# A change to a kernel

A Trainium2 kernel in Tile for eight cores. Each change is traced through the code before it is run; then its result is given, and at the end why.

## The inputs

From the reference program:

~~~python
kernel_name = 'mk_adaln_d1_jaxref_r4_d3448b'
~~~

The reference program's inputs, by name, type and shape, before any split over the cores:

~~~text
L0_attn_x: bfloat16 [2, 4096, 256]
L0_attn_f_in_proj: bfloat16 [1024, 256]
L0_attn_f_conv_w: bfloat16 [512, 1, 4]
L0_attn_f_conv_b: bfloat16 [512]
L0_attn_f_x_proj: bfloat16 [96, 512]
L0_attn_f_dt_w: bfloat16 [512, 64]
L0_attn_f_dt_b: bfloat16 [512]
L0_attn_f_A_log: bfloat16 [512, 16]
L0_attn_f_D: bfloat16 [512]
L0_attn_f_out_proj: bfloat16 [256, 512]
L0_attn_b_in_proj: bfloat16 [1024, 256]
L0_attn_b_conv_w: bfloat16 [512, 1, 4]
L0_attn_b_conv_b: bfloat16 [512]
L0_attn_b_x_proj: bfloat16 [96, 512]
L0_attn_b_dt_w: bfloat16 [512, 64]
L0_attn_b_dt_b: bfloat16 [512]
L0_attn_b_A_log: bfloat16 [512, 16]
L0_attn_b_D: bfloat16 [512]
L0_attn_b_out_proj: bfloat16 [256, 512]
L0_attn_ln_g: bfloat16 [256]
L0_attn_ln_b: bfloat16 [256]
L0_ffn_w1_w: bfloat16 [1024, 256]
L0_ffn_w1_s: bfloat16 [1024]
L0_ffn_w2_w: bfloat16 [1024, 256]
L0_ffn_w2_s: bfloat16 [1024]
L0_ffn_h1_w: bfloat16 [1024, 1024]
L0_ffn_h1_s: bfloat16 [1024]
L0_ffn_h2_w: bfloat16 [1024, 1024]
L0_ffn_h2_s: bfloat16 [1024]
L0_ffn_w3_w: bfloat16 [256, 1024]
L0_ffn_w3_s: bfloat16 [256]
L0_c: bfloat16 [2, 256]
L0_wmod: bfloat16 [256, 1536]
~~~

## The kernel

This version passes the check below.

~~~python
from concourse import mybir
import concourse.bass as bass
from concourse.kernels.custom_comms.mesh import tile_mesh_allgather_device, tile_mesh_alltoall_device
F = mybir.dt.float32
BF = mybir.dt.bfloat16
ACT = mybir.ActivationFunctionType
ALU = mybir.AluOpType
ALLC = ("core_a", "core_b", "hbm")
GROUPS = [list(range(8))]
EPS = 1e-5
NCH = 8
T = 512
def input_shard_spec():
    s = {
        "L0_attn_x": ("core_a", None, None),
        "L0_c": ("core_a", None),
        "L0_ffn_w3_w": (None, ALLC),
    }
    for n in ("w1", "w2", "h1", "h2"):
        s[f"L0_ffn_{n}_w"] = (ALLC, None)
        s[f"L0_ffn_{n}_s"] = (ALLC,)
    return s
def kernel(tc, ins, outs):
    nc = tc.nc
    V, S, G, PE, SP = nc.vector, nc.scalar, nc.gpsimd, nc.tensor, nc.sync
    ins = {k: v[(slice(None),) * len(v.shape)] for k, v in ins.items()}
    out = outs[0]
    x_in = ins["L0_attn_x"][0].rearrange("(n p) m -> n p m", p=128)
    pid_sp = SP.partition_id()
    dir_sp = (pid_sp // 2) % 2
    half_sp = pid_sp % 2
    k_sp = pid_sp % 4
    pid_v = V.partition_id()
    dir_v = (pid_v // 2) % 2
    pid_a = S.partition_id()
    dir_a = (pid_a // 2) % 2
    base_a = (pid_a // 4) * 4
    from contextlib import ExitStack
    es = ExitStack()
    with es:
        pool = lambda name, bufs, **k: es.enter_context(tc.tile_pool(name=name, bufs=bufs, **k))
        cst = pool("cst", 1)
        dram = pool("dram", 1, space=bass.MemoryType.DRAM)
        dramr = pool("dramr", 2, space=bass.MemoryType.DRAM)
        w1 = pool("w1", 1)
        w2 = pool("w2", 2)
        w3 = pool("w3", 3)
        wa = pool("wa", 4)
        psd = pool("psd", 2, space=bass.MemoryType.PSUM)
        psy = pool("psy", 1, space=bass.MemoryType.PSUM)
        psg = pool("psg", 2, space=bass.MemoryType.PSUM)
        def gbank(name="pg"):
            return psg.tile([128, 512], F, name=name, tag="pg")
        xin = {}
        def load_x(c):
            xt = w2.tile([128, 4, 256], BF, name="xt")
            for k in range(4):
                ti = 4 * c + k
                SP.dma_start(out=xt[:, k, :], in_=x_in[bass.ds(dir_sp * (31 - 2 * ti) + ti, 1)].rearrange("n p m -> (n p) m"))
            xin[c] = xt
        load_x(0)
        def staged(name, shape):
            d = dram.tile([2] + shape, BF, name=f"st_{name}")
            for i, p in enumerate(("f", "b")):
                (SP if i == 0 else S).dma_start(out=d[i], in_=ins[f"L0_attn_{p}_{name}"])
            return d
        st_ip = staged("in_proj", [1024, 256])
        st_cw = staged("conv_w", [512, 1, 4])
        st_cb = staged("conv_b", [512])
        st_xp = staged("x_proj", [96, 512])
        st_dw = staged("dt_w", [512, 64])
        st_db = staged("dt_b", [512])
        st_al = staged("A_log", [512, 16])
        st_D = staged("D", [512])
        st_op = staged("out_proj", [256, 512])
        cT = cst.tile([128, 2], BF, name="cT")
        SP.dma_start(out=cT[:], in_=ins["L0_c"].rearrange("o (b p) -> p (o b)", p=128))
        wmod = cst.tile([128, 2, 1536], BF, name="wmod")
        S.dma_start(out=wmod[:], in_=ins["L0_wmod"].rearrange("(b p) e -> p b e", p=128))
        I = cst.tile([128, 128], BF, name="I")
        IJ = cst.tile([128, 2, 128], BF, name="IJ")
        P = cst.tile([128, 128], BF, name="P")
        mask = cst.tile([128, 32], BF, name="mask")
        G.memset(IJ[:], 1.0)
        G.affine_select(out=IJ[:, 0, :], in_=IJ[:, 0, :], compare_op=ALU.is_equal, fill=0.0, base=0, pattern=[[-1, 128]], channel_multiplier=1)
        G.affine_select(out=IJ[:, 1, :], in_=IJ[:, 1, :], compare_op=ALU.is_equal, fill=0.0, base=-127, pattern=[[1, 128]], channel_multiplier=1)
        V.tensor_copy(I[:], IJ[:, 0, :])
        V.tensor_copy(P[:], IJ[:, bass.ds(dir_v, 1), :].rearrange("p a b -> p (a b)"))
        J = IJ[:, 1, :]
        V.tensor_reduce(out=mask[:], in_=IJ[:, 0, :].rearrange("p (q j) -> p j q", q=4), op=ALU.max, axis=mybir.AxisListType.X)
        ipx = w3.tile([128, 4, 256], BF, name="ipx", tag="h")
        ipz = w3.tile([128, 2, 256], BF, name="ipz", tag="hc")
        ipd = st_ip[bass.ds(dir_sp, 1)].rearrange("a (h p) m -> (a p) h m", p=128)
        own = half_sp * 2
        oth = 2 - half_sp * 2
        SP.dma_start(out=ipx[:, 0:2, :], in_=ipd[:, bass.ds(own, 2), :])
        SP.dma_start(out=ipx[:, 2:4, :], in_=ipd[:, bass.ds(oth, 2), :])
        SP.dma_start(out=ipz[:], in_=ipd[:, bass.ds(own + 4, 2), :])
        cw = cst.tile([128, 4, 4], BF, name="cw")
        cwd = st_cw[bass.ds(dir_sp, 1)].rearrange("a (h p) o k -> (a p) h (o k)", p=128)
        SP.dma_start(out=cw[:, 0:2, :], in_=cwd[:, bass.ds(own, 2), :])
        SP.dma_start(out=cw[:, 2:4, :], in_=cwd[:, bass.ds(oth, 2), :])
        cb = cst.tile([128, 4, 1], BF, name="cb")
        cbd = st_cb[bass.ds(dir_sp, 1)].rearrange("a (h p o) -> (a p) h o", p=128, o=1)
        SP.dma_start(out=cb[:, 0:2, :], in_=cbd[:, bass.ds(own, 2), :])
        SP.dma_start(out=cb[:, 2:4, :], in_=cbd[:, bass.ds(oth, 2), :])
        xp = w3.tile([96, 4, 128], BF, name="xp", tag="hc")
        xpd = st_xp[bass.ds(dir_sp, 1)].rearrange("a r (h c) -> (a r) h c", c=128)
        SP.dma_start(out=xp[:, 0:2, :], in_=xpd[:, bass.ds(own, 2), :])
        SP.dma_start(out=xp[:, 2:4, :], in_=xpd[:, bass.ds(oth, 2), :])
        dw = cst.tile([128, 2, 64], BF, name="dw")
        SP.dma_start(out=dw[:], in_=st_dw[bass.ds(dir_sp, 1)].rearrange("a (h p) r -> (a p) h r", p=128)[:, bass.ds(own, 2), :])
        al = cst.tile([128, 2, 16], BF, name="al")
        SP.dma_start(out=al[:], in_=st_al[bass.ds(dir_sp, 1)].rearrange("a (h p) r -> (a p) h r", p=128)[:, bass.ds(own, 2), :])
        dbD = cst.tile([128, 2, 2, 1], BF, name="dbD")
        for i, d in enumerate((st_db, st_D)):
            SP.dma_start(out=dbD[:, i], in_=d[bass.ds(dir_sp, 1)].rearrange("a (h p o) -> (a p) h o", p=128, o=1)[:, bass.ds(own, 2), :])
        opw = w3.tile([128, 2, 256], BF, name="opw", tag="hc")
        opd = st_op[bass.ds(dir_sp, 1)].rearrange("a (b p) (h c) -> (a p) b h c", p=128, c=256)
        SP.dma_start(out=opw[:].rearrange("p b (o c) -> p b o c", o=1), in_=opd[:, :, bass.ds(half_sp, 1), :])
        csf = cst.tile([128, 2], F, name="csf")
        S.activation(csf[:], cT[:], ACT.Silu)
        csp = cst.tile([128, 3, 2], BF, name="csp")
        r1 = cst.tile([128, 2], F, name="r1")
        r2 = cst.tile([128, 2], F, name="r2")
        V.tensor_copy(csp[:, 0], csf[:])
        V.tensor_sub(r1[:], csf[:], csp[:, 0])
        V.tensor_copy(csp[:, 1], r1[:])
        V.tensor_sub(r2[:], r1[:], csp[:, 1])
        V.tensor_copy(csp[:, 2], r2[:])
        pm = gbank()
        for i, v in enumerate((1, 0, 4, 3)):
            for mb in range(2):
                n = 0
                for part in range(3):
                    for kb in range(2):
                        PE.matmul(pm[:, i * 2 + mb:i * 2 + mb + 1], wmod[:, kb, v * 256 + mb * 128:v * 256 + mb * 128 + 128], csp[:, part, kb:kb + 1], start=(n == 0), stop=(n == 5))
                        n += 1
        modp = cst.tile([128, 4, 2], F, name="modp")
        V.tensor_copy(modp[:].rearrange("p a b -> p (a b)"), pm[:, 0:8])
        V.tensor_scalar_add(modp[:, 0:3:2, :], modp[:, 0:3:2, :], 1.0)
        CA, SA, CB, SB = (lambda mb, i=i: modp[:, i, mb:mb + 1] for i in range(4))
        cwf = cst.tile([128, 16], F, name="cwf")
        V.tensor_copy(cwf[:], cw[:].rearrange("p a b -> p (a b)"))
        cbf = cst.tile([128, 4], F, name="cbf")
        V.tensor_copy(cbf[:], cb[:].rearrange("p a b -> p (a b)"))
        dbDf = cst.tile([128, 2, 2], F, name="dbDf")
        V.tensor_copy(dbDf[:], dbD[:].rearrange("p a b o -> p a (b o)"))
        dg = wa.tile([128, 16, 128], BF, name="dg", tag="a")
        for i in range(16):
            (V if i % 2 == 0 else V).tensor_scalar_mul(dg[:, i, :], I[:], cwf[:, i:i + 1])
        Wt = cst.tile([128, 4, 2, 512], BF, name="Wt")
        for tap in range(4):
            for mb in range(2):
                pw = gbank()
                for g in range(4):
                    PE.matmul(pw[:, g * 128:(g + 1) * 128], ipx[:, g, mb * 128:(mb + 1) * 128], dg[:, g * 4 + tap, :], start=True, stop=True)
                if mb == 0:
                    V.tensor_copy(Wt[:, tap, mb, :], pw[:])
                else:
                    S.copy(Wt[:, tap, mb, :], pw[:])
        Wz = cst.tile([128, 2, 256], BF, name="Wz")
        pw = gbank()
        for mb in range(2):
            for g in range(2):
                PE.matmul(pw[:, mb * 256 + g * 128:mb * 256 + (g + 1) * 128], ipz[:, g, mb * 128:(mb + 1) * 128], I[:], start=True, stop=True)
        V.tensor_copy(Wz[:].rearrange("p a b -> p (a b)"), pw[:])
        xpA = cst.tile([128, 4, 80], BF, name="xpA")
        xpB = cst.tile([128, 4, 16], BF, name="xpB")
        pw = gbank()
        pw4 = pw[:, 0:384].rearrange("p (g c) -> p g c", g=4)
        for g in range(4):
            PE.matmul(pw4[:, g, :], xp[:, g, :], I[0:96, 0:96], start=True, stop=True)
        V.tensor_copy(xpA[:, :, 0:64], pw4[:, :, 0:64])
        V.tensor_copy(xpA[:, :, 64:80], pw4[:, :, 80:96])
        V.tensor_copy(xpB[:], pw4[:, :, 64:80])
        dwT = cst.tile([64, 2, 128], BF, name="dwT")
        pw = gbank()
        for g in range(2):
            PE.matmul(pw[0:64, g * 128:(g + 1) * 128], dw[:, g, :], I[:], start=True, stop=True)
        V.tensor_copy(dwT[:].rearrange("p a b -> p (a b)"), pw[0:64, 0:256])
        opT = cst.tile([128, 2, 256], BF, name="opT")
        pw = gbank()
        for g in range(2):
            for mb in range(2):
                PE.matmul(pw[:, g * 256 + mb * 128:g * 256 + (mb + 1) * 128], opw[:, mb, g * 128:(g + 1) * 128], I[:], start=True, stop=True)
        V.tensor_copy(opT[:].rearrange("p a b -> p (a b)"), pw[:])
        Aneg = cst.tile([128, 32], F, name="Aneg")
        S.activation(Aneg[:], al[:].rearrange("p a b -> p (a b)"), ACT.Exp)
        V.tensor_scalar_mul(Aneg[:], Aneg[:], -1.0)
        dD = cst.tile([128, 2, 128], BF, name="dD")
        for g in range(2):
            V.tensor_scalar_mul(dD[:, g, :], I[:], dbDf[:, 1, g:g + 1])
        nh = cst.tile([128, 4], F, name="nh")
        G.memset(nh[:], -0.5)
        halo = cst.tile([128, 2, 3], BF, name="halo")
        G.memset(halo[:], 0.0)
        hl = cst.tile([128, 2, 16], F, name="hl")
        V.memset(hl[:], 0.0)
        send = cst.tile([128, 8, 256], BF, name="send")
        G.memset(send[:], 0.0)
        wown = cst.tile([128, 22 * 128], BF, name="wown", tag="ev")
        wall = cst.tile([128, 8, 22 * 128], BF, name="wall")
        modb = cst.tile([128, 4, 256], F, name="modb")
        def prep_ffn():
            wn = {}
            for n, cols in (("w1", 256), ("w2", 256), ("h1", 1024), ("h2", 1024)):
                t = (w2 if cols == 1024 else w1).tile([128, cols], BF, name=f"nat_{n}", tag={"w1": "xn2_0", "w2": "xn2_1"}.get(n, "hA"))
                SP.dma_start(out=t[:], in_=ins[f"L0_ffn_{n}_w"])
                s1 = cst.tile([128, 1], BF, name=f"s_{n}")
                SP.dma_start(out=s1[:], in_=ins[f"L0_ffn_{n}_s"].rearrange("(p o) -> p o", o=1))
                s1f = cst.tile([128, 1], F, name=f"sf_{n}")
                V.tensor_copy(s1f[:], s1[:])
                d = cst.tile([128, 128], BF, name=f"d_{n}")
                V.tensor_scalar_mul(d[:], I[:], s1f[:])
                wn[n] = (t, d)
            t3 = cst.tile([128, 2, 128], BF, name="nat_w3")
            SP.dma_start(out=t3[:], in_=ins["L0_ffn_w3_w"].rearrange("(b p) k -> p b k", p=128))
            s3 = cst.tile([128, 2], BF, name="s_w3")
            SP.dma_start(out=s3[:], in_=ins["L0_ffn_w3_s"].rearrange("(b p) -> p b", p=128))
            s3f = cst.tile([128, 2], F, name="sf_w3")
            V.tensor_copy(s3f[:], s3[:])
            d3 = cst.tile([128, 2, 128], BF, name="d_w3")
            for b in range(2):
                V.tensor_scalar_mul(d3[:, b, :], I[:], s3f[:, b:b + 1])
            blocks = []
            for n, nb in (("w1", 2), ("w2", 2), ("h1", 8), ("h2", 8)):
                t, d = wn[n]
                blocks += [(t[:, k * 128:(k + 1) * 128], d[:]) for k in range(nb)]
            blocks += [(t3[:, b, :], d3[:, b, :]) for b in range(2)]
            yield
            for i0 in range(0, 22, 4):
                bl = blocks[i0:i0 + 4]
                pw = gbank()
                for i, (l, r) in enumerate(bl):
                    PE.matmul(pw[:, i * 128:(i + 1) * 128], l, r, start=True, stop=True)
                yield
                S.copy(wown[:, i0 * 128:(i0 + len(bl)) * 128], pw[:, 0:len(bl) * 128])
            tile_mesh_allgather_device(tc, wall[:], wown[:], "R P F -> S P R F", replica_groups=GROUPS)
            yield
            csb = cst.tile([128, 3, 2, 128], BF, name="csb", tag="recv4")
            V.tensor_copy(csb[:], csp[:].unsqueeze(3).broadcast_to([128, 3, 2, 128]))
            lnt = w2.tile([128, 2, 256], BF, name="lnt", tag="th")
            for i, n in enumerate(("ln_g", "ln_b")):
                SP.dma_start(out=lnt[:, i, :], in_=ins[f"L0_attn_{n}"].rearrange("(o m) -> o m", o=1).broadcast_to([128, 256]))
            def bc(v):
                pw = gbank()
                n = 0
                for part in range(3):
                    for kb in range(2):
                        PE.matmul(pw[:, 0:256], csb[:, part, kb, :], wmod[:, kb, v * 256:(v + 1) * 256], start=(n == 0), stop=(n == 5))
                        n += 1
                return pw
            def gate(pw, dst):
                sg = w1.tile([128, 256], F, name="sg", tag="t2")
                ab = w1.tile([128, 256], F, name="ab", tag="x1_0")
                V.tensor_scalar(sg[:], pw[:, 0:256], 0.0, 2.0, ALU.is_ge, ALU.mult)
                V.tensor_scalar_add(sg[:], sg[:], -1.0)
                V.tensor_mul(ab[:], sg[:], pw[:, 0:256])
                V.scalar_tensor_tensor(dst, ab[:], 0.25, sg[:], ALU.max, ALU.mult)
            ga = w1.tile([128, 256], F, name="ga", tag="d2")
            pw = bc(2)
            yield
            gate(pw, ga[:])
            pw = bc(5)
            yield
            gate(pw, modb[:, 3, :])
            yield
            V.tensor_mul(modb[:, 0, :], ga[:], lnt[:, 0, :])
            pw = bc(1)
            yield
            V.scalar_tensor_tensor(modb[:, 1, :], pw[:, 0:256], 1.0, ga[:], ALU.add, ALU.mult)
            pw = bc(0)
            yield
            V.tensor_add(modb[:, 2, :], pw[:, 0:256], lnt[:, 1, :])
            V.tensor_mul(modb[:, 2, :], modb[:, 2, :], ga[:])
            yield
            for r in range(8):
                G.tensor_mul(wall[:, r, 20 * 128:22 * 128], wall[:, r, 20 * 128:22 * 128], modb[:, 3, :])
                yield
        ch = {}
        def rstd(var_ap, n, eps, name):
            ve = w2.tile([128, 4], F, name="ve_" + name)
            V.tensor_scalar_add(ve[:, 0:n], var_ap, eps)
            rs = w2.tile([128, 4], F, name="rs_" + name)
            G.tensor_tensor(rs[:, 0:n], ve[:, 0:n], nh[:, 0:n], ALU.pow)
            return rs
        def norm(c):
            xt = xin.pop(c)
            st = w2.tile([128, 4, 6], F, name="st")
            mv = w2.tile([128, 4, 2], F, name="mv")
            for k in range(4):
                V.bn_stats(st[:, k, :], xt[:, k, :])
                if k == 1:
                    yield
            for k in range(4):
                V.bn_aggr(mv[:, k, :], st[:, k, :])
            rs = rstd(mv[:, :, 1], 4, EPS, "p")
            yield
            xn = xns[c] = w1.tile([128, 4, 256], BF, name="xn")
            for k in range(4):
                V.tensor_scalar(xn[:, k, :], xt[:, k, :], mv[:, k, 0:1], rs[:, k:k + 1], ALU.subtract, ALU.mult)
            if c + 2 < NCH:
                load_x(c + 2)
            yield
        xns = {}
        def prologue(c):
            d = ch[c] = {}
            xn = xns.pop(c)
            hT = w1.tile([128, 2, 3 + T], BF, name="hT")
            pts = []
            for mb in range(2):
                pt = gbank()
                pts.append(pt)
                for k in range(4):
                    PE.matmul(pt[:, k * 128:(k + 1) * 128], xn[:, k, mb * 128:(mb + 1) * 128], P[:], start=True, stop=True)
            yield
            G.tensor_copy(hT[:, :, 0:3], halo[:])
            for mb in range(2):
                S.activation(hT[:, mb, 3:], pts[mb][:], ACT.Identity, bias=SA(mb), scale=CA(mb))
            G.tensor_copy(halo[:], hT[:, :, T:T + 3])
            xz = w2.tile([128, 6, T], BF, name="xz")
            xi, zs = d["xi"], d["zs"] = xz[:, 0:4, :], xz[:, 4:6, :]
            for g0 in range(0, 4, 2):
                pts = []
                for g in range(g0, g0 + 2):
                    pt = gbank()
                    pts.append(pt)
                    n = 0
                    for tap in range(4):
                        for mb in range(2):
                            PE.matmul(pt[:], Wt[:, tap, mb, g * 128:(g + 1) * 128], hT[:, mb, tap:tap + T], start=(n == 0), stop=(n == 7))
                            n += 1
                yield
                for g in range(g0, g0 + 2):
                    S.activation(xz[:, g, :], pts[g - g0][:], ACT.Identity, bias=cbf[:, g:g + 1])
            yield
            pts = []
            for g in range(2):
                pt = gbank()
                pts.append(pt)
                for mb in range(2):
                    PE.matmul(pt[:], Wz[:, mb, g * 128:(g + 1) * 128], hT[:, mb, 3:3 + T], start=(mb == 0), stop=(mb == 1))
            yield
            for g in range(2):
                S.copy(xz[:, 4 + g, :], pts[g][:])
            xzf = xz[:].rearrange("p a b -> p (a b)")
            S.activation(xzf, xzf, ACT.Silu)
            yield
            pt = gbank()
            for g in range(4):
                PE.matmul(pt[0:80, :], xpA[:, g, :], xi[:, g, :], start=(g == 0), stop=(g == 3))
            pt2 = gbank()
            pb = pt2[:, 0:128].rearrange("p (b s) -> p b s", s=16)
            for b in range(8):
                for par in range(2):
                    for g in range(4):
                        PE.matmul(pb[64 * par:64 * par + 64, b, :], xi[:, g, b::8], xpB[:, g, :], start=(g == 0), stop=(g == 3))
            yield
            dcs = w1.tile([80, T], BF, name="dcs")
            S.copy(dcs[:], pt[0:80, :])
            dc = d["dc"] = dramr.tile([16, T], BF, name="dcd")
            SP.dma_start(out=dc[:], in_=dcs[64:80, :])
            BT = w2.tile([128, 8, 8], BF, name="BT")
            pv = pt2[:, 0:128].rearrange("p (b pp r s) -> p b pp r s", b=8, pp=4, r=2)
            for par in range(2):
                V.tensor_copy(BT[64 * par:64 * par + 64].rearrange("p b (pp s) -> p b pp s", pp=4), pv[64 * par:64 * par + 64, :, :, par, :])
            dgB = d["dgB"] = w2.tile([128, 8, 32, 8], BF, name="dgB")
            G.tensor_mul(dgB[:], mask[:].unsqueeze(1).unsqueeze(3).broadcast_to([128, 8, 32, 8]), BT[:].unsqueeze(2).broadcast_to([128, 8, 32, 8]))
            pts = []
            for g in range(2):
                pt = gbank()
                pts.append(pt)
                PE.matmul(pt[:], dwT[:, g, :], dcs[0:64, :], start=True, stop=True)
            yield
            dt = d["dt"] = w2.tile([128, 2, T], BF, name="dt")
            for g in range(2):
                S.activation(dt[:, g, :], pts[g][:], ACT.Softplus, bias=dbDf[:, 0, g:g + 1])
            u = w1.tile([128, 2, T], BF, name="u")
            for g in range(2):
                V.tensor_mul(u[:, g, :], dt[:, g, :], xi[:, g, :])
            yield
            uT = d["uT"] = w2.tile([128, 2, 8, 128], BF, name="uT")
            for g in range(2):
                pts = []
                for b0 in range(0, 8, 4):
                    pt = gbank()
                    pts.append(pt)
                    for b in range(4):
                        for par in range(2):
                            PE.matmul(pt[64 * par:64 * par + 64, b * 128:(b + 1) * 128], u[:, g, b0 + b::8], I[:], start=True, stop=True)
                yield
                for i, b0 in enumerate((0, 4)):
                    S.copy(uT[:, g, b0:b0 + 4, :].rearrange("p a b -> p (a b)"), pts[i][:])
            yield
        recv = {}
        NP = 16 * NCH
        A_, PD_, H_, HC_, CQ_, YAC_ = {}, {}, {}, {}, {}, {}
        def idx(n):
            return n // 16, (n % 16) // 2, n % 2
        def e_cq(n):
            c, p, g = idx(n)
            t = CQ_[n // 4] = w2.tile([128, 4, T], BF, name="Cq")
            SP.dma_start(out=t[:], in_=ch[c]["dc"][2 * p:2 * p + 4, :].unsqueeze(0).broadcast_to([128, 4, T]))
        def e_exp(n):
            c, p, g = idx(n)
            a = A_[n] = wa.tile([128, 2, T], F, name="a")
            for s in range(2):
                i = g * 16 + 2 * p + s
                S.activation(a[:, s, :], ch[c]["dt"][:, g, :], ACT.Exp, scale=Aneg[:, i:i + 1])
        def e_pd(n):
            c, p, g = idx(n)
            par, pp = p % 2, p // 2
            uT, dgB = ch[c]["uT"], ch[c]["dgB"]
            pd = PD_[n] = psd.tile([128, T, 2], F, name="pd")
            for b in range(8):
                for q in range(2):
                    r = 64 * par + 32 * q
                    PE.matmul(pd[:, q * 256 + b:(q + 1) * 256:8, :], uT[r:r + 32, g, b, :], dgB[r:r + 32, b, :, 2 * pp:2 * pp + 2], start=True, stop=True, skip_group_check=True)
        def e_scan(n):
            c, p, g = idx(n)
            h = H_[n] = w3.tile([128, 2, T], BF, name="h")
            a, pd = A_.pop(n), PD_.pop(n)
            for s in range(2):
                V.tensor_tensor_scan(h[:, s, :], a[:, s, :], pd[:, :, s], hl[:, g, 2 * p + s:2 * p + s + 1], ALU.mult, ALU.add)
        def e_hc(n):
            c, p, g = idx(n)
            h = H_.pop(n)
            hc = HC_[n] = w3.tile([128, 2, T], BF, name="hc")
            G.tensor_mul(hc[:], h[:], CQ_[n // 4][:, 2 * (p % 2):2 * (p % 2) + 2, :])
            if c + 1 < NCH:
                G.tensor_copy(hl[:, g, 2 * p:2 * p + 2], h[:, :, T - 1])
        def e_yac(n):
            c, p, g = idx(n)
            if p == 0:
                YAC_[c, g] = psy.tile([128, T], F, name=f"yac{g}")
                PE.matmul(YAC_[c, g][:], dD[:, g, :], ch[c]["xi"][:, g, :], start=True, stop=False, skip_group_check=True)
            hc = HC_.pop(n)
            for s in range(2):
                PE.matmul(YAC_[c, g][:], I[:], hc[:, s, :], start=False, stop=(p == 7 and s == 1), skip_group_check=True)
        def post(c):
            zs = ch[c]["zs"]
            yg = w1.tile([128, 2, T], BF, name="yg")
            for g in range(2):
                V.tensor_mul(yg[:, g, :], YAC_[c, g][:], zs[:, g, :])
                yield
            snd = send
            pos = []
            for k in range(0, 4, 2):
                po = gbank()
                pos.append(po)
                for kk in range(2):
                    for g in range(2):
                        PE.matmul(po[:, kk * 256:(kk + 1) * 256], yg[:, g, (k + kk) * 128:(k + kk + 1) * 128], opT[:, g, :], start=(g == 0), stop=(g == 1))
            yield
            for k in range(0, 4, 2):
                for kk in range(2):
                    slot = base_a + (k + kk) + dir_a * (3 - 2 * (k + kk))
                    S.copy(snd[:, bass.ds(slot, 1), :].rearrange("p a b -> p (a b)"), pos[k // 2][:, kk * 256:(kk + 1) * 256])
            rv = recv[c] = cst.tile([128, 8, 256], BF, name=f"recv{c}", tag=f"recv{c if c < 5 else 8 - c}")
            tile_mesh_alltoall_device(tc, rv[:], snd[:], replica_groups=GROUPS)
            yield
        def ffn(c):
            js = (c, NCH - 1 - c)
            last = c == NCH - 1
            x1s, xn2s, pfs, xos, ths = [], [], [], [], []
            for ji, j in enumerate(js):
                xo = w2.tile([128, 256], BF, name="xo")
                xos.append(xo)
                SP.dma_start(out=xo[:], in_=x_in[bass.ds(k_sp + 4 * j, 1)].rearrange("n p m -> (n p) m"))
            yield
            for ji, j in enumerate(js):
                pf = gbank()
                pfs.append(pf)
                rf, rb = recv[j], recv[NCH - 1 - j]
                for hh, (r_, M, sl) in enumerate(((rf, I[:], (0, 1, 4, 5)), (rb, J, (2, 3, 6, 7)))):
                    for n, s_ in enumerate(sl):
                        PE.matmul(pf[:, hh * 256:(hh + 1) * 256], M, r_[:, s_, :], start=(n == 0), stop=(n == 3))
            yield
            for ji in range(2):
                th = w2.tile([128, 512], BF, name="th")
                ths.append(th)
                S.activation(th[:], pfs[ji][:], ACT.Tanh, scale=0.5)
            yield
            def mixA(ji):
                xo, th = xos[ji], ths[ji]
                st = w2.tile([128, 2, 6], F, name="st2")
                mv = w2.tile([128, 2, 2], F, name="mv2")
                dd = w2.tile([128, 256], BF, name="dd")
                V.tensor_add(dd[:], th[:, 0:256], th[:, 256:512])
                V.bn_stats(st[:, 0, :], xo[:])
                V.bn_stats(st[:, 1, :], dd[:])
                for i in range(2):
                    V.bn_aggr(mv[:, i, :], st[:, i, :])
                ve = w2.tile([128, 2], F, name="ve2")
                V.tensor_scalar_add(ve[:, 0:1], mv[:, 0, 1:2], EPS)
                V.tensor_scalar_add(ve[:, 1:2], mv[:, 1, 1:2], 16 * EPS)
                rs = w2.tile([128, 2], F, name="rs2")
                G.tensor_tensor(rs[:], ve[:], nh[:, 0:2], ALU.pow)
                t3 = w2.tile([128, 256], BF, name="t3")
                G.tensor_add(t3[:], xo[:], modb[:, 2, :])
                mixd[ji] = (dd, mv, rs, t3)
            def mixB(ji):
                xo = xos[ji]
                dd, mv, rs, t3 = mixd[ji]
                t2 = w1.tile([128, 256], F, name="t2")
                V.scalar_tensor_tensor(t2[:], xo[:], mv[:, 0, 0:1], modb[:, 1, :], ALU.subtract, ALU.mult)
                V.scalar_tensor_tensor(t2[:], t2[:], rs[:, 0:1], t3[:], ALU.mult, ALU.add)
                d2 = w1.tile([128, 256], F, name="d2")
                V.scalar_tensor_tensor(d2[:], dd[:], mv[:, 1, 0:1], modb[:, 0, :], ALU.subtract, ALU.mult)
                x1 = w1.tile([128, 256], F, name="x1", tag=f"x1_{ji}")
                V.scalar_tensor_tensor(x1[:], d2[:], rs[:, 1:2], t2[:], ALU.mult, ALU.add)
                x1s.append(x1)
                st3 = w2.tile([128, 6], F, name="st3")
                mv3 = w2.tile([128, 2], F, name="mv3")
                V.bn_stats(st3[:], x1[:])
                V.bn_aggr(mv3[:], st3[:])
                mixd[ji] = (mv3, rstd(mv3[:, 1:2], 1, EPS, "f"))
            def mixC(ji):
                mv3, rs3 = mixd[ji]
                xn2 = w1.tile([128, 256], BF, name="xn2", tag=f"xn2_{ji}")
                V.tensor_scalar(xn2[:], x1s[ji][:], mv3[:, 0:1], rs3[:, 0:1], ALU.subtract, ALU.mult)
                xn2s.append(xn2)
            mixd = {}
            mixA(0)
            yield
            mixB(0)
            mixA(1)
            yield
            mixC(0)
            mixB(1)
            yield
            mixC(1)
            pt = gbank()
            for mb in range(2):
                for ji in range(2):
                    PE.matmul(pt[:, mb * 256 + ji * 128:mb * 256 + (ji + 1) * 128], xn2s[ji][:, mb * 128:(mb + 1) * 128], I[:], start=True, stop=True)
            yield
            h2 = w1.tile([128, 2, 256], BF, name="h2")
            for mb in range(2):
                V.tensor_scalar(h2[:, mb, :], pt[:, mb * 256:(mb + 1) * 256], CB(mb), SB(mb), ALU.mult, ALU.add)
            flat = lambda t, o: t[:, o:o + 2, :].rearrange("p a b -> p (a b)")
            hA = w2.tile([128, 8, 256], BF, name="hA", tag="hA")
            def l1(o, base):
                pt = gbank()
                for oo in range(2):
                    for k in range(2):
                        PE.matmul(pt[:, oo * 256:(oo + 1) * 256], wall[:, o + oo, (base + k) * 128:(base + k + 1) * 128], h2[:, k, :], start=(k == 0), stop=(k == 1))
                return pt
            if last:
                for o in range(0, 8, 2):
                    pa, pb = l1(o, 0), l1(o, 2)
                    S.activation(flat(hA, o), pa[:], ACT.Silu)
                    V.tensor_mul(flat(hA, o), flat(hA, o), pb[:])
            else:
                for o in range(0, 8, 4):
                    pts = [l1(o, 0), l1(o + 2, 0)]
                    yield
                    for i in range(2):
                        S.copy(flat(hA, o + 2 * i), pts[i][:])
                hAf = hA[:].rearrange("p a b -> p (a b)")
                S.activation(hAf, hAf, ACT.Silu)
                yield
                for o in range(0, 8, 4):
                    pts = [l1(o, 2), l1(o + 2, 2)]
                    yield
                    for i in range(2):
                        V.tensor_mul(flat(hA, o + 2 * i), flat(hA, o + 2 * i), pts[i][:])
                yield
            for base in (4, 12):
                hB = w2.tile([128, 8, 256], BF, name="hB", tag="hA")
                def lh(o):
                    pt = gbank()
                    for oo in range(2):
                        for k in range(8):
                            PE.matmul(pt[:, oo * 256:(oo + 1) * 256], wall[:, o + oo, (base + k) * 128:(base + k + 1) * 128], hA[:, k, :], start=(k == 0), stop=(k == 7))
                    return pt
                if last:
                    for o in range(0, 8, 2):
                        pt = lh(o)
                        S.activation(flat(hB, o), pt[:], ACT.Gelu)
                else:
                    for o in range(0, 8, 4):
                        pts = [lh(o), lh(o + 2)]
                        yield
                        for i in range(2):
                            S.copy(flat(hB, o + 2 * i), pts[i][:])
                    hBf = hB[:].rearrange("p a b -> p (a b)")
                    S.activation(hBf, hBf, ACT.Gelu)
                    yield
                hA = hB
            y = w1.tile([128, 2, 256], BF, name="y")
            pt = gbank()
            for ji in range(2):
                for k in range(8):
                    PE.matmul(pt[:, ji * 256:(ji + 1) * 256], hA[:, k, ji * 128:(ji + 1) * 128], wall[:, k, 20 * 128:22 * 128], start=(k == 0), stop=(k == 7))
            yield
            for ji in range(2):
                V.tensor_add(y[:, ji, :], pt[:, ji * 256:(ji + 1) * 256], x1s[ji][:])
            ev = cst.tile([128, 8, 512], BF, name="ev", tag="ev")
            tile_mesh_allgather_device(tc, ev[:], y[:].rearrange("p a b -> p (a b)"), "R P F -> S P R F", replica_groups=GROUPS)
            yield
            for b in range(2):
                for ji, j in enumerate(js):
                    SP.dma_start(out=out[b, 512 * j:512 * (j + 1), :].rearrange("(k p) m -> p k m", p=128), in_=ev[:, 4 * b:4 * b + 4, ji * 256:(ji + 1) * 256])
            yield
        def run(g):
            for _ in g:
                pass
        NORM = [-5, -4, -2]
        PRO = [0, 1, 2, 3, 4, 5, 7, 9, 10, 11, 12, 13]
        POST = [1, 2, 3, 4]
        FFN = [1, 6, 7, 8, 9, 10, 11, 12, 13, 14, 15, 16, 17, 18, 19, 20, 21, 22, 23, 24, 25, 31]
        FFN7 = [1, 6, 7, 8, 9, 10, 11, 12, 12, 13, 13, 13, 14, 14, 15, 15, 16, 16, 17, 17, 18, 24]
        PREP = [3, 5, 6, 8, 10, 13, 14, 15, 19, 21, 22, 24, 26, 29, 30, 35, 37, 38, 40, 42, 45, 46, 47, 48]
        sched = {}
        def plan(g, base, slots):
            for x in slots:
                sched.setdefault(base + x, []).append(g)
        M = mybir.EngineType
        with tc.manual_schedule(engines={M.Activation, M.PE, M.DVE, M.Pool}):
            load_x(1)
            run(norm(0))
            run(prologue(0))
            run(norm(1))
            for c in range(NCH):
                base = 16 * c
                if c > 0:
                    plan(post(c - 1), base, POST)
                if c + 1 < NCH:
                    plan(prologue(c + 1), base, PRO)
                if c + 2 < NCH:
                    plan(norm(c + 2), base + 16, NORM)
                if c >= 5:
                    plan(ffn(c - 1), base, FFN if c < 7 else FFN7)
            plan(prep_ffn(), 0, PREP)
            e_cq(0)
            e_exp(0)
            e_exp(1)
            e_pd(0)
            for i in range(NP):
                if i + 4 < NP and i % 4 == 0:
                    e_cq(i + 4)
                if i + 2 < NP:
                    e_exp(i + 2)
                if i + 1 < NP:
                    e_pd(i + 1)
                if i >= 2:
                    e_yac(i - 2)
                e_scan(i)
                e_hc(i)
                for g_ in sched.pop(i, []):
                    next(g_, None)
            e_yac(NP - 2)
            e_yac(NP - 1)
            fin = post(NCH - 1)
            run(fin)
            for k in sorted(sched):
                for g_ in sched[k]:
                    next(g_, None)
            run(ffn(NCH - 1))
~~~

## The check

Each version is built for the chip and then run in the instruction-level simulator with its race detector on. The run must end, and the outputs must be finite and agree with the reference within bounds. A version can fail by a data race, a semaphore race, a deadlock, NaN or inf, wrong values, a read of memory that it has not written, or a refusal by the build. The simulator fills memory that was never written with NaN and refuses most reads of bytes that still belong to an earlier tile. Tile gives a tile its slot at its first write; tiles of one tag take their slots in the order in which the code first writes them, while other ready work may be reordered; a deadlock over slots is found when the kernel is built.

## Change 1, to the kernel above

~~~diff
--- before.py
+++ after.py
@@ -45,10 +45,11 @@
         w1 = pool("w1", 1)
         w2 = pool("w2", 2)
         w3 = pool("w3", 3)
+        w4 = pool("w4", 4)
         wa = pool("wa", 4)
         psd = pool("psd", 2, space=bass.MemoryType.PSUM)
         psy = pool("psy", 1, space=bass.MemoryType.PSUM)
-        psg = pool("psg", 2, space=bass.MemoryType.PSUM)
+        psg = pool("psg", 3, space=bass.MemoryType.PSUM)
         def gbank(name="pg"):
             return psg.tile([128, 512], F, name=name, tag="pg")
         xin = {}
@@ -253,7 +254,7 @@
                 return pw
             def gate(pw, dst):
                 sg = w1.tile([128, 256], F, name="sg", tag="t2")
-                ab = w1.tile([128, 256], F, name="ab", tag="x1_0")
+                ab = w2.tile([128, 256], F, name="ab", tag="x1_0")
                 V.tensor_scalar(sg[:], pw[:, 0:256], 0.0, 2.0, ALU.is_ge, ALU.mult)
                 V.tensor_scalar_add(sg[:], sg[:], -1.0)
                 V.tensor_mul(ab[:], sg[:], pw[:, 0:256])
@@ -308,6 +309,7 @@
             d = ch[c] = {}
             xn = xns.pop(c)
             hT = w1.tile([128, 2, 3 + T], BF, name="hT")
+            G.tensor_copy(hT[:, :, 0:3], halo[:])
             pts = []
             for mb in range(2):
                 pt = gbank()
@@ -315,26 +317,21 @@
                 for k in range(4):
                     PE.matmul(pt[:, k * 128:(k + 1) * 128], xn[:, k, mb * 128:(mb + 1) * 128], P[:], start=True, stop=True)
             yield
-            G.tensor_copy(hT[:, :, 0:3], halo[:])
             for mb in range(2):
                 S.activation(hT[:, mb, 3:], pts[mb][:], ACT.Identity, bias=SA(mb), scale=CA(mb))
-            G.tensor_copy(halo[:], hT[:, :, T:T + 3])
             xz = w2.tile([128, 6, T], BF, name="xz")
             xi, zs = d["xi"], d["zs"] = xz[:, 0:4, :], xz[:, 4:6, :]
-            for g0 in range(0, 4, 2):
-                pts = []
-                for g in range(g0, g0 + 2):
-                    pt = gbank()
-                    pts.append(pt)
-                    n = 0
-                    for tap in range(4):
-                        for mb in range(2):
-                            PE.matmul(pt[:], Wt[:, tap, mb, g * 128:(g + 1) * 128], hT[:, mb, tap:tap + T], start=(n == 0), stop=(n == 7))
-                            n += 1
-                yield
-                for g in range(g0, g0 + 2):
-                    S.activation(xz[:, g, :], pts[g - g0][:], ACT.Identity, bias=cbf[:, g:g + 1])
-            yield
+            for g in range(4):
+                pt = gbank()
+                for tap in range(4):
+                    for mb in range(2):
+                        PE.matmul(pt[:], Wt[:, tap, mb, g * 128:(g + 1) * 128], hT[:, mb, tap:tap + T], start=(tap == 0 and mb == 0), stop=(tap == 3 and mb == 1), skip_group_check=True)
+                    if tap == 1:
+                        yield
+                if g == 0:
+                    G.tensor_copy(halo[:], hT[:, :, T:T + 3])
+                yield
+                S.activation(xz[:, g, :], pt[:], ACT.Identity, bias=cbf[:, g:g + 1])
             pts = []
             for g in range(2):
                 pt = gbank()
@@ -366,7 +363,8 @@
             for par in range(2):
                 V.tensor_copy(BT[64 * par:64 * par + 64].rearrange("p b (pp s) -> p b pp s", pp=4), pv[64 * par:64 * par + 64, :, :, par, :])
             dgB = d["dgB"] = w2.tile([128, 8, 32, 8], BF, name="dgB")
-            G.tensor_mul(dgB[:], mask[:].unsqueeze(1).unsqueeze(3).broadcast_to([128, 8, 32, 8]), BT[:].unsqueeze(2).broadcast_to([128, 8, 32, 8]))
+            half_dgB = lambda b0: G.tensor_mul(dgB[:, b0:b0 + 4], mask[:].unsqueeze(1).unsqueeze(3).broadcast_to([128, 4, 32, 8]), BT[:, b0:b0 + 4].unsqueeze(2).broadcast_to([128, 4, 32, 8]))
+            half_dgB(0)
             pts = []
             for g in range(2):
                 pt = gbank()
@@ -376,6 +374,7 @@
             dt = d["dt"] = w2.tile([128, 2, T], BF, name="dt")
             for g in range(2):
                 S.activation(dt[:, g, :], pts[g][:], ACT.Softplus, bias=dbDf[:, 0, g:g + 1])
+            half_dgB(4)
             u = w1.tile([128, 2, T], BF, name="u")
             for g in range(2):
                 V.tensor_mul(u[:, g, :], dt[:, g, :], xi[:, g, :])
@@ -397,11 +396,11 @@
         NP = 16 * NCH
         A_, PD_, H_, HC_, CQ_, YAC_ = {}, {}, {}, {}, {}, {}
         def idx(n):
-            return n // 16, (n % 16) // 2, n % 2
+            return n // 16, n % 8, (n // 8) % 2
         def e_cq(n):
             c, p, g = idx(n)
-            t = CQ_[n // 4] = w2.tile([128, 4, T], BF, name="Cq")
-            SP.dma_start(out=t[:], in_=ch[c]["dc"][2 * p:2 * p + 4, :].unsqueeze(0).broadcast_to([128, 4, T]))
+            t = CQ_[n] = w4.tile([128, 2, T], BF, name="Cq")
+            SP.dma_start(out=t[:], in_=ch[c]["dc"][2 * p:2 * p + 2, :].unsqueeze(0).broadcast_to([128, 2, T]))
         def e_exp(n):
             c, p, g = idx(n)
             a = A_[n] = wa.tile([128, 2, T], F, name="a")
@@ -427,13 +426,13 @@
             c, p, g = idx(n)
             h = H_.pop(n)
             hc = HC_[n] = w3.tile([128, 2, T], BF, name="hc")
-            G.tensor_mul(hc[:], h[:], CQ_[n // 4][:, 2 * (p % 2):2 * (p % 2) + 2, :])
+            G.tensor_mul(hc[:], h[:], CQ_.pop(n)[:])
             if c + 1 < NCH:
                 G.tensor_copy(hl[:, g, 2 * p:2 * p + 2], h[:, :, T - 1])
         def e_yac(n):
             c, p, g = idx(n)
             if p == 0:
-                YAC_[c, g] = psy.tile([128, T], F, name=f"yac{g}")
+                YAC_[c, g] = psy.tile([128, T], F, name="yac")
                 PE.matmul(YAC_[c, g][:], dD[:, g, :], ch[c]["xi"][:, g, :], start=True, stop=False, skip_group_check=True)
             hc = HC_.pop(n)
             for s in range(2):
@@ -445,18 +444,15 @@
                 V.tensor_mul(yg[:, g, :], YAC_[c, g][:], zs[:, g, :])
                 yield
             snd = send
-            pos = []
             for k in range(0, 4, 2):
                 po = gbank()
-                pos.append(po)
                 for kk in range(2):
                     for g in range(2):
                         PE.matmul(po[:, kk * 256:(kk + 1) * 256], yg[:, g, (k + kk) * 128:(k + kk + 1) * 128], opT[:, g, :], start=(g == 0), stop=(g == 1))
-            yield
-            for k in range(0, 4, 2):
+                yield
                 for kk in range(2):
                     slot = base_a + (k + kk) + dir_a * (3 - 2 * (k + kk))
-                    S.copy(snd[:, bass.ds(slot, 1), :].rearrange("p a b -> p (a b)"), pos[k // 2][:, kk * 256:(kk + 1) * 256])
+                    S.copy(snd[:, bass.ds(slot, 1), :].rearrange("p a b -> p (a b)"), po[:, kk * 256:(kk + 1) * 256])
             rv = recv[c] = cst.tile([128, 8, 256], BF, name=f"recv{c}", tag=f"recv{c if c < 5 else 8 - c}")
             tile_mesh_alltoall_device(tc, rv[:], snd[:], replica_groups=GROUPS)
             yield
@@ -471,17 +467,14 @@
             yield
             for ji, j in enumerate(js):
                 pf = gbank()
-                pfs.append(pf)
                 rf, rb = recv[j], recv[NCH - 1 - j]
                 for hh, (r_, M, sl) in enumerate(((rf, I[:], (0, 1, 4, 5)), (rb, J, (2, 3, 6, 7)))):
                     for n, s_ in enumerate(sl):
                         PE.matmul(pf[:, hh * 256:(hh + 1) * 256], M, r_[:, s_, :], start=(n == 0), stop=(n == 3))
-            yield
-            for ji in range(2):
+                yield
                 th = w2.tile([128, 512], BF, name="th")
                 ths.append(th)
-                S.activation(th[:], pfs[ji][:], ACT.Tanh, scale=0.5)
-            yield
+                S.activation(th[:], pf[:], ACT.Tanh, scale=0.5)
             def mixA(ji):
                 xo, th = xos[ji], ths[ji]
                 st = w2.tile([128, 2, 6], F, name="st2")
@@ -508,7 +501,7 @@
                 V.scalar_tensor_tensor(t2[:], t2[:], rs[:, 0:1], t3[:], ALU.mult, ALU.add)
                 d2 = w1.tile([128, 256], F, name="d2")
                 V.scalar_tensor_tensor(d2[:], dd[:], mv[:, 1, 0:1], modb[:, 0, :], ALU.subtract, ALU.mult)
-                x1 = w1.tile([128, 256], F, name="x1", tag=f"x1_{ji}")
+                x1 = w2.tile([128, 256], F, name="x1", tag=f"x1_{ji}")
                 V.scalar_tensor_tensor(x1[:], d2[:], rs[:, 1:2], t2[:], ALU.mult, ALU.add)
                 x1s.append(x1)
                 st3 = w2.tile([128, 6], F, name="st3")
@@ -553,20 +546,17 @@
                     S.activation(flat(hA, o), pa[:], ACT.Silu)
                     V.tensor_mul(flat(hA, o), flat(hA, o), pb[:])
             else:
-                for o in range(0, 8, 4):
-                    pts = [l1(o, 0), l1(o + 2, 0)]
+                for o in range(0, 8, 2):
+                    pt = l1(o, 0)
                     yield
-                    for i in range(2):
-                        S.copy(flat(hA, o + 2 * i), pts[i][:])
+                    S.copy(flat(hA, o), pt[:])
                 hAf = hA[:].rearrange("p a b -> p (a b)")
                 S.activation(hAf, hAf, ACT.Silu)
                 yield
-                for o in range(0, 8, 4):
-                    pts = [l1(o, 2), l1(o + 2, 2)]
+                for o in range(0, 8, 2):
+                    pt = l1(o, 2)
                     yield
-                    for i in range(2):
-                        V.tensor_mul(flat(hA, o + 2 * i), flat(hA, o + 2 * i), pts[i][:])
-                yield
+                    V.tensor_mul(flat(hA, o), flat(hA, o), pt[:])
             for base in (4, 12):
                 hB = w2.tile([128, 8, 256], BF, name="hB", tag="hA")
                 def lh(o):
@@ -580,11 +570,10 @@
                         pt = lh(o)
                         S.activation(flat(hB, o), pt[:], ACT.Gelu)
                 else:
-                    for o in range(0, 8, 4):
-                        pts = [lh(o), lh(o + 2)]
+                    for o in range(0, 8, 2):
+                        pt = lh(o)
                         yield
-                        for i in range(2):
-                            S.copy(flat(hB, o + 2 * i), pts[i][:])
+                        S.copy(flat(hB, o), pt[:])
                     hBf = hB[:].rearrange("p a b -> p (a b)")
                     S.activation(hBf, hBf, ACT.Gelu)
                     yield
@@ -607,11 +596,11 @@
         def run(g):
             for _ in g:
                 pass
-        NORM = [-5, -4, -2]
-        PRO = [0, 1, 2, 3, 4, 5, 7, 9, 10, 11, 12, 13]
-        POST = [1, 2, 3, 4]
-        FFN = [1, 6, 7, 8, 9, 10, 11, 12, 13, 14, 15, 16, 17, 18, 19, 20, 21, 22, 23, 24, 25, 31]
-        FFN7 = [1, 6, 7, 8, 9, 10, 11, 12, 12, 13, 13, 13, 14, 14, 15, 15, 16, 16, 17, 17, 18, 24]
+        NORM = [-7, -5, -3]
+        PRO = [-1, 0, 1, 2, 3, 4, 5, 6, 7, 8, 9, 10, 11, 12, 13, 14, 15]
+        POST = [0, 2, 3, 4, 5]
+        FFN = [1, 8, 9, 10, 11, 12, 13, 14, 14, 15, 15, 16, 17, 17, 18, 18, 19, 20, 21, 22, 23, 24, 25, 26, 27, 28, 29, 30, 36]
+        FFN7 = [1, 8, 9, 10, 11, 11, 12, 12, 13, 13, 13, 14, 14, 14, 15, 15, 15, 16, 16, 16, 16, 16, 17, 17, 17, 17, 17, 18, 18, 19, 24]
         PREP = [3, 5, 6, 8, 10, 13, 14, 15, 19, 21, 22, 24, 26, 29, 30, 35, 37, 38, 40, 42, 45, 46, 47, 48]
         sched = {}
         def plan(g, base, slots):
@@ -628,33 +617,36 @@
                 if c > 0:
                     plan(post(c - 1), base, POST)
                 if c + 1 < NCH:
-                    plan(prologue(c + 1), base, PRO)
+                    g_ = prologue(c + 1)
+                    if c == 0:
+                        next(g_)
+                    plan(g_, base, PRO[1:] if c == 0 else PRO)
                 if c + 2 < NCH:
                     plan(norm(c + 2), base + 16, NORM)
                 if c >= 5:
                     plan(ffn(c - 1), base, FFN if c < 7 else FFN7)
             plan(prep_ffn(), 0, PREP)
-            e_cq(0)
+            for n in range(3):
+                e_cq(n)
             e_exp(0)
             e_exp(1)
             e_pd(0)
             for i in range(NP):
-                if i + 4 < NP and i % 4 == 0:
-                    e_cq(i + 4)
-                if i + 2 < NP:
-                    e_exp(i + 2)
                 if i + 1 < NP:
                     e_pd(i + 1)
                 if i >= 2:
                     e_yac(i - 2)
                 e_scan(i)
                 e_hc(i)
+                if i + 3 < NP:
+                    e_cq(i + 3)
                 for g_ in sched.pop(i, []):
                     next(g_, None)
+                if i + 2 < NP:
+                    e_exp(i + 2)
             e_yac(NP - 2)
             e_yac(NP - 1)
-            fin = post(NCH - 1)
-            run(fin)
+            run(post(NCH - 1))
             for k in sorted(sched):
                 for g_ in sched[k]:
                     next(g_, None)
~~~

### Trace

1. Hunks in order.
- Pools: new `w4` (4 bufs); `psg` goes from 2 to 3 bufs.
- `ab` and `x1` move from `w1` to `w2`, tags `x1_0`, `x1_1`.
- `prologue`: the halo copy into `hT` moves up. The conv loop handles one bank per `g` with a yield in mid-group. The halo save moves after the `g == 0` matmuls.
- `dgB` is built in two halves.
- `idx` now returns `n // 16, n % 8, (n // 8) % 2`, so all eight p for g=0 come first, then g=1.
- `Cq` becomes one [128, 2, 512] tile per n, in `w4`.
- `YAC_[c, g]` takes the name `"yac"` instead of `f"yac{g}"`.
- `post` and `ffn` use one PSUM bank per step; the slot lists NORM, PRO, POST, FFN and FFN7 change.
- Main loop: `e_cq` runs three ahead, `e_exp` after the scheduled steps, and `prologue(1)` takes one step before the loop.

2. PSUM banks. `pd` is [128, 512, 2] fp32, 4096 bytes, so 2 banks × 2 bufs = 4. `psg` is 3 × 1 = 3. `psy` has bufs=1. The old names yac0 and yac1 made two slots; now there is one name, hence one slot, 1 bank. The total is 8, the number of banks the Trainium skill's PSUM page gives. It fits only because the two accumulators share a slot.

3. SBUF space, in bytes per partition with tiles padded to 32.
- `cst`: small operands, masks and `wmod` 7,968; `Wt` to `dD` 12,160; `nh`, `halo`, `hl`, `send` 4,288; `ev`, `wall`, `modb` 57,344; FFN preparation 2,368; five recv tags 20,480. Sum 104,608.
- `w1`: 14,368 without x1.
- `w2`: 27,744 × 2 = 55,488 with x1.
- `w3` 12,288; `wa` 16,384; `w4` 2,048 × 4 = 8,192.
- Total 211,328, against about 208 KiB = 212,992 in the SBUF page. It fits by 1,664 bytes on that figure.

4. Is `hT`'s halo still right? `G.tensor_copy(hT[:, :, 0:3], halo[:])` precedes the activations into columns 3 onward. The save `G.tensor_copy(halo[:], hT[:, :, T:T + 3])` follows both activations and comes before the next chunk's halo read. Disjoint columns, same order of values: closed.

5. Are `dc`, `dt` and `uT` ready in program order for the next chunk? Counting the new prologue's steps: step 1 is the transposes, steps 2–9 are four conv groups of two steps, step 10 is Wz, 11 Silu, 12 the x_proj matmuls, 13 the write of `dc`, 14 `dt`, 15–17 `uT`. With PRO, step 13 is at slot 11, and `e_cq(16)` comes at i=13, after it. Step 14 is at slot 12, and `e_exp(16)` comes at i=14. The g=0 `uT` copies are in step 16, slot 14; `e_pd(16)` comes at i=15. The g=1 copies are in step 17, slot 15, and their first reader is `e_pd(24)` at i=23. `half_dgB(4)` is in step 14 too. All are written before being read.

6. Does `Cq` match? `dc[2 * p:2 * p + 2, :]` yields two rows for p, the shape of `h`. Four slots hold n..n+3; `e_cq(i + 3)` comes after `e_hc(i)` has popped its tile. No trouble.

7. `hl[:, g, 2 * p:2 * p + 2]`: written at n in chunk c, read at n+16. The new order keeps the distance of 16. Fine.

8. The single `yac` slot: does each accumulator get read before the other half's tile needs the slot? First trips, c=0:
- n=0: p=0, g=0. `e_yac(0)` at i=2 first writes YAC(0,0), which takes the only slot.
- n=1..7: p=1..7, g=0. `e_yac(7)` at i=9 ends the group with `stop=True`.
- n=8: p=0, g=1. `e_yac(8)` at i=10 first writes YAC(0,1), through `PE.matmul(YAC_[c, g][:], dD[:, g, :], ...)`. It needs YAC(0,0) released.

9. Who releases YAC(0,0)? Its only reader is in `post(0)`: `V.tensor_mul(yg[:, g, :], YAC_[c, g][:], zs[:, g, :])` with g=0. `plan(post(c - 1), base, POST)` places `post(0)` at c=1, base 16, and POST now begins with 0, so that step runs at i=16. This is after `e_yac(8)` at i=10. The read of the old tile is written after the new tile's first write to its slot.

10. Could the read be moved ahead? The loop is inside `tc.manual_schedule(engines={M.Activation, M.PE, M.DVE, M.Pool})`. PE and DVE are both among those engines, so the printed order is their order. On DVE, `V.tensor_mul` for YAC(0,0) comes after `e_scan(10)` to `e_scan(16)`. On PE, `e_pd(11)` is written at i=10 just before `e_yac(8)`, while `e_pd(12)` is written at i=11, after it. `e_scan(12)` reads `PD_` of n=12. So PE waits at `e_yac(8)` for DVE's `tensor_mul`; DVE reaches that only past `e_scan(12)`; and `e_scan(12)` waits for `e_pd(12)`, behind the blocked PE matmul. The cycle is closed.

11. Even without manual order, is there a way out? The first writes of tag `yac` go in code order, and YAC(0,0)'s release needs the `tensor_mul` of `post(0)`. A reordering that lifts it is conceivable, but the manual schedule names both engines, so it is not available.

12. The middle trip shows the same: YAC(4,1) is first written at i=74, while YAC(4,0) is read at i=80. The chunk boundary inverts the written order a second time. `post(0)`'s g=1 read has POST slot 2, i=18, but `e_yac(16)` at i=18 comes before the scheduled steps of that trip, so YAC(1,0) would need the slot before YAC(0,1) is read. The last chunk has it as well: `run(post(NCH - 1))` comes after `e_yac(NP - 1)`, and YAC(7,0) is still unread at `e_yac(120)`.

13. Remaining places: `post` and `ffn` now hold one bank at a time, or two in the `last` branch, within three `psg` slots. `x1` with two bufs only relaxes reuse. The new copies stay on engines that may touch PSUM; the halved `dgB` on Pool reads `mask` and `BT` in SBUF.

14. Weighing: space and banks fit by the sums above, and the operands are legal. The single accumulator slot makes a wait cycle certain on the written schedule, met first at i=10. Nothing wrong in value can be seen before it. The forecast is a deadlock over the `yac` slot, found while the kernel is built.

Verdict before the run: it deadlocks (chance of passing: 4 in 100).

### Result

The version deadlocked.

~~~text
concourse.bass_interp.DeadlockException: Deadlock detected!
Tile xt_1334 (needed by I-1335, InstDMACopy from kernel.py::60) is waiting for a slot of tag 'xt' (without tag= or offset=, a tile's tag is its name) of pool 'w2' (bufs=2); all of that tag's slots are held by xt_406, xt_626.
Tile yac_1102 (needed by I-1103, InstMatmult from kernel.py::436) is waiting for a slot of tag 'yac' (without tag= or offset=, a tile's tag is its name) of pool 'psy' (bufs=1); all of that tag's slots are held by yac_758.
Tile Cq_1271 (needed by I-1272, InstDMACopy from kernel.py::403) is waiting for a slot of tag 'Cq' (without tag= or offset=, a tile's tag is its name) of pool 'w4' (bufs=4); all of that tag's slots are held by Cq_1030, Cq_1073, Cq_1112, Cq_1218.
Tile hc_1215 (needed by I-1216, InstTensorTensor from kernel.py::429) is waiting for a slot of tag 'hc' (without tag= or offset=, a tile's tag is its name) of pool 'w3' (bufs=3); all of that tag's slots are held by hc_1027, hc_1070, hc_1109.
If the tiles on a line above must be live at the same time, raise bufs= for their tag or give some of them another tag.
Core 0, ins I-1104, InstMatmult from kernel.py::439 deadlocked waiting for instruction I-1103, InstMatmult from kernel.py::436 to start in instruction I-1104
Core 0, ins I-1105, InstMatmult from kernel.py::439 deadlocked waiting for instruction I-1104, InstMatmult from kernel.py::439 to start in instruction I-1105
Core 0, ins I-1115, InstMatmult from kernel.py::349 deadlocked waiting for instruction I-1105, InstMatmult from kernel.py::439 to start in instruction I-1115
Core 0, ins I-1116, InstMatmult from kernel.py::349 deadlocked waiting for instruction I-1115, InstMatmult from kernel.py::349 to start in instruction I-1116
Core 0, ins I-1117, InstMatmult from kernel.py::349 deadlocked waiting for instruction I-1116, InstMatmult from kernel.py::349 to start in instruction I-1117
[cut]
~~~

## Trying a fix

Steps 8 to 12 found it: `yac_1102` waits at line 436 for the one `psy` slot held by `yac_758`. The repair reads each half before the next first write, slots 9 and 17, the last chunk included. `ev` has the same slip: read 132, rewrite 130.

~~~diff
--- before.py
+++ after.py
@@ -599,6 +599,6 @@
         NORM = [-7, -5, -3]
         PRO = [-1, 0, 1, 2, 3, 4, 5, 6, 7, 8, 9, 10, 11, 12, 13, 14, 15]
-        POST = [0, 2, 3, 4, 5]
-        FFN = [1, 8, 9, 10, 11, 12, 13, 14, 14, 15, 15, 16, 17, 17, 18, 18, 19, 20, 21, 22, 23, 24, 25, 26, 27, 28, 29, 30, 36]
+        POST = [-7, 1, 3, 4, 5]
+        FFN = [1, 8, 9, 10, 11, 12, 13, 14, 14, 15, 15, 16, 17, 17, 18, 18, 19, 20, 21, 22, 23, 24, 25, 26, 27, 28, 29, 30, 33]
         FFN7 = [1, 8, 9, 10, 11, 11, 12, 12, 13, 13, 13, 14, 14, 14, 15, 15, 15, 16, 16, 16, 16, 16, 17, 17, 17, 17, 17, 18, 18, 19, 24]
         PREP = [3, 5, 6, 8, 10, 13, 14, 15, 19, 21, 22, 24, 26, 29, 30, 35, 37, 38, 40, 42, 45, 46, 47, 48]
@@ -626,4 +626,6 @@
                 if c >= 5:
                     plan(ffn(c - 1), base, FFN if c < 7 else FFN7)
+            fin = post(NCH - 1)
+            plan(fin, 16 * NCH, POST[:1])
             plan(prep_ffn(), 0, PREP)
             for n in range(3):
@@ -647,5 +649,5 @@
             e_yac(NP - 2)
             e_yac(NP - 1)
-            run(post(NCH - 1))
+            run(fin)
             for k in sorted(sched):
                 for g_ in sched[k]:
~~~

Each `yac` half is now read after its last matmul and before its successor's first; chunk 7 reads at 121 and after the loop. `yg` and `xz` stay free in time. The hidden risk is `psg`: at i=104, 105, 106 and 109 four banks are wanted in code order, but the releasing ScalarE or VectorE reads depend on no blocked matmul. SBUF leaves only 1,664 bytes by the trace's sum. A pass is likelier than not. Chance of passing: 77 in 100.

The patched version passed the check.

The run confirms the patch for the check; it was not run on a chip. It cures the `yac` cycle with `bufs=3` and the shared slot kept, gives up no part of the change, and closes the chunk boundary and last chunk. "`ev` has the same slip" claims too much: the numbers 132 and 130 are right, but those reads are DMAs on SP, which `tc.manual_schedule` does not name. The 36 to 33 edit is unproven, tested by no run alone.

## Why change 1 failed

A tile in a one-buffer pool gives up its slot only after its last reader, and under `tc.manual_schedule` PE and DVE follow the written order. So that reader must be written early enough not to depend on a matmul behind the next tile's first write. The rule comes from `bufs=1` on `psy` together with the manual schedule. Before the change, `f"yac{g}"` gave each half its own slot.

On a chip. The build stops while the instructions are being ordered, so no program exists and nothing reaches a chip.

The trace in hindsight. The cause was reached before the run; steps 8 to 10 decided it and hold. Recounted: bank total 8; prologue steps 13, 14, 16 and 17 at slots 11, 12, 14 and 15; YAC(4,1) at i=74 against a read at i=80.

Of the two places that step 12 adds, the collision in the last chunk follows from the code; at i=18 only the written order is inverted, since that read depends on no matmul behind `e_yac(16)`. The patched version has neither. Step 13 counts each holder of `psg` alone. With `prologue` and two `ffn` generators together, four banks are wanted in code order at i=104, and the releasing copies stand behind no blocked matmul. The pass shows that the build accepts the space and that the `hT`, `Cq` and `uT` orders give right values; it does not confirm the sum of 211,328 bytes itself.

To carry over. When a change puts tiles that had slots of their own into one slot of a one-buffer pool under a manual schedule, compare the place of each tile's last read in the written order with that of the next tile's first write. Do so within one trip too, as at i=18, and include the chunk boundary and the last chunk.
